# A change to a kernel

A Trainium2 kernel in raw Bass. Each change is traced through the code before it is run; then its result is given, and at the end why.

## The inputs

From the reference program:

~~~python
kernel_name = 'mk_adj_preln_d1_adj_r2_e262c9'
_drawn_inputs = setup_inputs
def setup_inputs(seed: int=0):
    np.random.seed(seed)
    _w = jnp.asarray
    def _rec_inputs():
        import jax
        import jax.numpy as jnp
        _gk = jax.random.key(seed)
        x = -0.0002422 + 1 * jax.random.normal(jax.random.fold_in(_gk, 1), (64, 128, 512), jnp.float32)
        _w = (1.0 + jnp.arange(128, dtype=jnp.float32)) ** (-0.5)
        _w = _w / _w.mean()
        _pij = jnp.clip(0.03125 * _w[:, None] * _w[None, :], 0.0, 1.0)
        _a = jax.random.uniform(jax.random.fold_in(_gk, 2), (64, 128, 128)) < _pij
        adj = _a.astype(jnp.int32)
        return (x, adj)
    x, adj = _rec_inputs()
    def _L0_gnn_setup():
        import jax, jax.numpy as jnp
        import numpy as np
        IN_DIM = 512
        OUT_DIM = 512
        BATCH = 128
        NUM_OBJS = 100
        key = jax.random.key(seed)
        k1, k2, k3, k4, k5 = jax.random.split(key, 5)
        stdv = 1.0 / np.sqrt(OUT_DIM)
        feature = jax.random.normal(k1, (BATCH, NUM_OBJS, IN_DIM), dtype=jnp.float32)
        graph = jax.random.randint(k2, (BATCH, NUM_OBJS, NUM_OBJS), 0, 2, dtype=jnp.int32)
        weight = jax.random.uniform(k3, (IN_DIM, OUT_DIM), dtype=jnp.float32, minval=-stdv, maxval=stdv)
        wq = jax.random.uniform(k4, (IN_DIM, OUT_DIM), dtype=jnp.float32, minval=-stdv, maxval=stdv)
        wk = jax.random.uniform(k5, (IN_DIM, OUT_DIM), dtype=jnp.float32, minval=-stdv, maxval=stdv)
        return {'feature': feature, 'graph': graph, 'weight': weight, 'wq': wq, 'wk': wk}
    _L0_gnn_all = _L0_gnn_setup()
    _L0_gnn_in = {k: v for k, v in _L0_gnn_all.items() if k in ('weight', 'wq', 'wk')}
    del _L0_gnn_all
    return {'x': x, 'adj': adj, 'L0_gnn_weight': _L0_gnn_in['weight'], 'L0_gnn_wq': _L0_gnn_in['wq'], 'L0_gnn_wk': _L0_gnn_in['wk']}
def setup_inputs(seed=0):
    import zlib
    import numpy as np
    out = dict(_drawn_inputs(seed))
    spreads = {}
    factors = {}
    for name, (base, spread) in spreads.items():
        noise = np.random.default_rng([zlib.crc32(name.encode()), seed]).standard_normal(out[name].shape)
        drawn = base * np.exp(spread * noise) if base else spread * noise
        out[name] = jnp.asarray(drawn.astype(out[name].dtype))
    for name, factor in factors.items():
        out[name] = (out[name] * factor).astype(out[name].dtype)
    return out
~~~

## The kernel

This version passes the check below. Parts that the changes do not touch are left out, as marked.

~~~python
import concourse.bass as bass
from concourse import mybir
from contextlib import ExitStack
def graph_attention_kernel(nc, x, adj, weight, wq, wk, out):
    F32, F16, BF16, I32 = mybir.dt.float32, mybir.dt.float16, mybir.dt.bfloat16, mybir.dt.int32
    ALU = mybir.AluOpType
    ACT = mybir.ActivationFunctionType
    AX = mybir.AxisListType
    B, N, D = x.shape
    K = D // N
    GB = 4
    G = B // GB
# ... lines 13 to 21 stand in the diff
    W_SHIFT = 12
    WARM = 7
    EPS = 1e-5
    H_SCALE = 2.0 ** 10
    W_TOP = 2.0 ** 13
    T_SCALE = 2.0 ** 15 / (H_SCALE * D * W_TOP)
# ... lines 28 to 31 left out
    def later(g):
        return not (isinstance(g, int) and g == 0)
    S1, S2, S3, S4 = range(4)
    T1, T2, T3, T4 = range(4)
    N_P1, N_P5, N_P2, N_P6, N_P7, N_P3, N_P4 = range(1, 8)
# ... lines 37 to 57 stand in the diff
    ctx = ExitStack()
    with ctx:
        def sb(name, shape, dt):
# ... lines 61 to 73 left out
        hT_hi = sb("hT_hi", [N, 2, 2 * GB, K, N], F16)
        hT_lo = sb("hT_lo", [N, 2, 2 * GB, K, N], F16)
        tT_hi = sb("tT_hi", [N, K, GB, N], F16)
        tT_lo = sb("tT_lo", [N, K, GB, N], F16)
# ... lines 78 to 81 left out
        p5_t, p5_v, c22_t, c22_v = (w_sb[:, k] for k in range(4))
        wt32 = sb("wt32", [N, 4, HK, HD], F32)
        w_hi = sb("w_hi", [N, K, D], F16)
        w_lo = sb("w_lo", [N, K, D], F16)
        m_hi = sb("m_hi", [N, K, D], F16)
        m_lo = sb("m_lo", [N, K, D], F16)
        wt_hi = sb("wt_hi", [N, 4, HK, HD], F16)
        wt_lo = sb("wt_lo", [N, 4, HK, HD], F16)
        mt_hi = sb("mt_hi", [N, 4, HK, HD], F16)
# ... lines 91 to 96 left out
        mt32 = sb("mt32", [N, 4, HK, HD], F32)
# ... lines 98 to 129 left out
        p_lo = sb("p_lo", [N, GB, N], F16)
        bank = [pb(f"bank{k}", [N, D], F32) for k in range(7)]
        s_bank = pb("s_bank", [N, GB, N], F32)
# ... lines 133 to 144 stand in the diff
        last_half = [bank[FREE][:, :HD], s_flat[:, :HD]]
        wT_bank = [bank[k][:].rearrange("p (k n) -> p k n", k=K) for k in (VB, VE, VA, TE)]
        top_bank = bank[FREE]
# ... lines 148 to 175 left out
        mt_summed = sem("mt_summed")
        mt_hi_made = sem("mt_hi_made")
        mt_split = sem("mt_split")
        whole_v = sem("whole_v")
        whole_t = sem("whole_t")
        t_filled = sem("t_filled")
        v_filled = sem("v_filled")
        t_copied = sem("t_copied")
        v_copied = sem("v_copied")
        t_summed = sem("t_summed")
        v_summed = sem("v_summed")
        t_hi = sem("t_hi")
        v_hi_made = sem("v_hi_made")
        t_split = sem("t_split")
        v_split = sem("v_split")
        out_filled = sem("out_filled")
        out_read = sem("out_read")
# ... lines 193 to 204 left out
        s_split = sem("s_split")
# ... lines 206 to 210 left out
        scores_filled = sem("scores_filled")
        max_found = sem("max_found")
        shift_made = sem("shift_made")
        scores_read = sem("scores_read")
# ... lines 215 to 218 left out
        p_split = sem("p_split")
# ... lines 220 to 223 left out
        def _(sp):
# ... lines 225 to 228 left out
            def transpose_mask(g):
# ... lines 230 to 233 left out
                sp.dma_start_transpose(maskT[:, s], mask[:, s].rearrange("p b m -> p (b m)")).then_inc(maskT_landed[s], 16)
            def transpose_first(b, n, landed):
                sp.wait_ge(h_hi_made, b + n)
                sp.dma_start_transpose(hT_hi[:, 0, b:b + n].rearrange("p b k n -> p (b k) n"),
                                       hn_hi[:, 0, b:b + n].rearrange("p b d -> p (b d)")).then_inc(landed, 16)
                sp.wait_ge(h_split, b + n)
                sp.dma_start_transpose(hT_lo[:, 0, b:b + n].rearrange("p b k n -> p (b k) n"),
                                       hn_lo[:, 0, b:b + n].rearrange("p b d -> p (b d)")).then_inc(landed, 16)
            def transpose_part(dst, src, s, f, landed):
                sp.dma_start_transpose(dst[:, s, f:f + GB].rearrange("p b k n -> p (b k) n"),
                                       src[:, s, f:f + GB].rearrange("p b d -> p (b d)")).then_inc(landed[s], 16)
# ... lines 245 to 252 stand in the diff
                transpose_part(hT_lo, hn_lo, g % 2, 0, hT_landed)
            def transpose_sums(g):
                sp.wait_ge(s_hi_made, sums(g, 4))
                transpose_part(hT_hi, hn_hi, g % 2, GB, sT_landed)
                sp.wait_ge(s_split, sums(g, 4))
                transpose_part(hT_lo, hn_lo, g % 2, GB, sT_landed)
            def store(g):
                for b in range(GB):
                    sp.wait_ge(out_read, GB * g + b + 1)
                    sp.dma_start(out_dram[:, g * GB + b:g * GB + b + 1, :],
                                 x_sb[:, g % UNROLL, b:b + 1]).then_inc(stored[g % UNROLL], 16)
            def period(g):
                if g + 1 < G:
                    transpose_h(g + 1)
                    transpose_sums(g + 1)
                store(g - 1)
                if g + 3 < G:
                    sp.wait_ge(stored[(g - 1) % UNROLL], 16 * GB * ((g - 1) // UNROLL + 1))
                    load_x(g + 3)
                if g + 1 < G:
                    transpose_mask(g + 1)
                if g + 3 < G:
                    load_adj(g + 3)
# ... lines 276 to 309 left out
        def _(pool):
# ... lines 311 to 330 left out
            def layernorm_scales(g):
                pool.wait_ge(meanvar_made, GB * g + GB)
                pool.wait_ge(h_made, GB * g)
                nc.gpsimd.tensor_tensor(var_eps[:], mean_var[:, :, 1], eps[:], ALU.add).then_inc(ln_step, 1)
                nc.gpsimd.tensor_tensor(neg_mean[:], mean_var[:, :, 0], minus_one[:], ALU.mult).then_inc(ln_step, 1)
                pool.wait_ge(ln_step, 4 * g + 6)
                nc.gpsimd.tensor_tensor(inv_std[:], var_eps[:], minus_half[:], ALU.pow).then_inc(ln_step, 1)
                pool.wait_ge(ln_step, 4 * g + 7)
                nc.gpsimd.tensor_tensor(rstd[:], inv_std[:], h_scale[:], ALU.mult).then_inc(ln_step, 1)
                pool.wait_ge(ln_step, 4 * g + 8)
                nc.gpsimd.tensor_tensor(shift[:], neg_mean[:], rstd[:], ALU.mult).then_inc(rstd_made, 1)
# ... lines 342 to 362 left out
            def sums_of_h(g, s):
                lo_of_h(g, s, 0)
                lo_of_h(g, s, 1)
                sum_s1(g)
                sum_s3(g)
                lo_of_h(g, s, 2)
                lo_of_h(g, s, 3)
                sum_s2(g)
                sum_s4(g)
            def lows_of_sums(g, s):
                for n, f in enumerate((S1, S3, S2, S4)):
                    lo_of_sum(g, s, n, f)
            def period(g, j):
                layernorm_scales(g + 2)
                sums_of_h(g + 2, j % 2)
                lows_of_sums(g + 2, j % 2)
# ... lines 379 to 385 left out
            nc.gpsimd.tensor_tensor(wt32[:, T1], w_sb[:, 0:HK, HD:], w_sb[:, 0:HK, :HD], ALU.subtract).then_inc(wt_summed, 1)
            nc.gpsimd.tensor_tensor(wt32[:, T3], w_sb[:, HK:, HD:], w_sb[:, 0:HK, HD:], ALU.subtract).then_inc(wt_summed, 1)
            layernorm_scales(1)
            pool.wait_ge(wt_summed, 1)
            nc.gpsimd.tensor_tensor(wt32[:, T2], w_sb[:, HK:, HD:], wt32[:, T1], ALU.subtract).then_inc(wt_summed, 1)
# ... lines 391 to 405 stand in the diff
            for g in REST:
                if g + 2 < G:
                    period(g, g)
# ... lines 409 to 411 left out
            pool.wait_ge(out_filled, GB * LAST)
            pool.wait_ge(last_p, 1)
            for b in (0, HG):
                pool.wait_ge(p_hi_made, GB * LAST + b + HG)
                nc.gpsimd.tensor_tensor(p_lo[:, b:b + HG], last_p32[:, b:b + HG], p_hi[:, b:b + HG],
                                        ALU.subtract).then_inc(p_split, HG)
# ... lines 418 to 420 left out
        @block.scalar
        def _(act):
            for r in (1, 3):
# ... lines 424 to 430 stand in the diff
                    act.wait_ge(s_made, sums(g, 0))
                nc.scalar.activation(h[:, b], x_sb[:, s, b], ACT.Relu, bias=shift[:, b:b + 1],
                                     scale=rstd[:, b:b + 1]).then_inc(h_made, 1)
            def hi_of_h(g, s, b, turns=0):
# ... lines 435 to 438 left out
                nc.scalar.activation(hn_hi[:, s, b], h[:, b], ACT.Copy).then_inc(h_hi_made, 1)
            def hi_of_sum(g, s, n, f):
                act.wait_ge(s_made, sums(g, n + 1))
                nc.scalar.activation(hn_hi[:, s, GB + f].rearrange("p (b d) -> p b d", b=HG), s32[:, f],
                                     ACT.Copy).then_inc(s_hi_made, 1)
            def t_quadrant(p, q):
                return tT_hi[:, HK * q:HK * (q + 1), HG * p:HG * (p + 1), :]
            def v_quadrant(p, q):
                return v_hi[:, HG * p:HG * (p + 1), HD * q:HD * (q + 1)]
            def t_view(src):
                return src.rearrange("p (c b n) -> p c b n", c=HK, b=HG)
            def v_view(src):
                return src.rearrange("p (b d) -> p b d", b=HG)
# ... lines 452 to 459 stand in the diff
                nc.scalar.activation(p5_t, bank[TE][:], ACT.Copy).then_inc(t_copied, 1)
            def copy_p1_v(g):
                act.wait_ge(v_filled, made_v(g, N_P1))
                act.wait_ge(v_split, 4 * g)
                nc.scalar.activation(bank[VB][:], bank[VA][:], ACT.Copy).then_inc(v_copied, 1)
            def copy_p5_v(g):
                act.wait_ge(v_filled, made_v(g, N_P5))
                nc.scalar.activation(p5_v, bank[VE][:], ACT.Copy).then_inc(v_copied, 1)
            def hi_of_t11(g):
                act.wait_ge(scores_filled, g)
                act.wait_ge(t_filled, made(g, N_P2))
                nc.scalar.activation(t_quadrant(0, 0), t_view(bank[TA][:]), ACT.Copy, scale=T_SCALE).then_inc(t_hi, 1)
            def hi_of_t22(g):
                act.wait_ge(t_summed, done(g, 2))
                nc.scalar.activation(t_quadrant(1, 1), t_view(c22_t), ACT.Copy, scale=T_SCALE).then_inc(t_hi, 1)
            def hi_of_t12(g):
                act.wait_ge(t_filled, made(g, N_P3))
                nc.scalar.activation(t_quadrant(0, 1), t_view(bank[TE][:]), ACT.Copy, scale=T_SCALE).then_inc(t_hi, 1)
            def hi_of_t21(g):
                act.wait_ge(t_filled, made(g, N_P4))
                nc.scalar.activation(t_quadrant(1, 0), t_view(bank[TB][:]), ACT.Copy, scale=T_SCALE).then_inc(t_hi, 1)
            def hi_of_v11(g):
                act.wait_ge(out_filled, GB * g)
# ... lines 483 to 489 stand in the diff
                nc.scalar.activation(v_quadrant(0, 1), v_view(bank[VE][:]), ACT.Copy, scale=T_SCALE).then_inc(v_hi_made, 1)
            def hi_of_v21(g):
                act.wait_ge(v_filled, made_v(g, N_P4))
                nc.scalar.activation(v_quadrant(1, 0), v_view(bank[VB][:]), ACT.Copy, scale=T_SCALE).then_inc(v_hi_made, 1)
            def exponentials(g):
                act.wait_ge(shift_made, g + 1)
                if later(g):
                    act.wait_ge(p_split, GB * g)
                    act.wait_ge(sum_scaled, g)
# ... lines 499 to 514 stand in the diff
                if later(g):
                    act.wait_ge(out_filled, GB * g)
                for b in graphs:
                    nc.scalar.activation(p_hi[:, b], exps[:, b], ACT.Copy, scale=row_inv[:, b:b + 1]).then_inc(p_hi_made, 1)
            def period(i, j, nxt2=True):
                g = i * UNROLL + j
                s2 = (j + 2) % UNROLL
                def hi_of_h2(b):
                    hi_of_h(g + 2, j % 2, b, turn(i, j))
                copy_p1_t(g)
# ... lines 525 to 534 stand in the diff
                if nxt2:
                    normalise_h(g + 2, s2, 0)
                    normalise_h(g + 2, s2, 1)
                    hi_of_h2(0)
                    normalise_h(g + 2, s2, 2)
# ... lines 540 to 573 left out
            for k in range(K):
                nc.scalar.activation(w_hi[:, k], w_sb[:, k], ACT.Copy, scale=w_scale[:]).then_inc(w_hi_made, 1)
            act.wait_ge(scale_step, 5)
            for k in range(K):
                act.wait_ge(m_filled, k + 1)
                nc.scalar.activation(m_hi[:, k], M_BANK[k], ACT.Copy, scale=m_scale[:]).then_inc(m_hi_made, 1)
            for k in range(K - 1):
                copy_m(k)
            for b in range(GB):
                normalise_h(1, 1, b)
                if b > 0:
# ... lines 585 to 648 stand in the diff
            for g in REST:
                period(g // UNROLL, g % UNROLL, nxt2=g + 2 < G)
            copy_p1_t(LAST)
            exponentials(LAST - 1)
            copy_p5_t(LAST)
# ... lines 654 to 676 left out
        def _(vec):
# ... lines 678 to 689 left out
            def lo_of_t(g, n, src, p, q):
                vec.wait_ge(t_hi, 4 * g + n + 1)
                nc.vector.scalar_tensor_tensor(t_quadrant(tT_lo, p, q), src.rearrange("p (c b n) -> p c b n", c=HK, b=HG),
                                               T_SCALE, t_quadrant(tT_hi, p, q), ALU.mult, ALU.subtract).then_inc(t_split, 1)
            def lo_of_v(g, n, src, p, q):
                vec.wait_ge(v_hi_made, 4 * g + n + 1)
                nc.vector.scalar_tensor_tensor(v_quadrant(v_lo, p, q), src.rearrange("p (b d) -> p b d", b=HG),
                                               T_SCALE, v_quadrant(v_hi, p, q), ALU.mult, ALU.subtract).then_inc(v_split, 1)
            def sum_x_t(g):
                vec.wait_ge(t_filled, made(g, N_P6))
                vec.wait_ge(t_copied, done(g, 2))
                nc.vector.tensor_tensor(bank[TE][:], bank[TB][:], p5_t, ALU.add).then_inc(t_summed, 1)
            def sum_c22_t(g):
                vec.wait_ge(t_filled, made(g, N_P7))
# ... lines 704 to 710 stand in the diff
                nc.vector.tensor_tensor(c22_v, bank[VB][:], p5_v, ALU.add).then_inc(v_summed, 1)
            def make_mask(g, s, loads):
                vec.wait_ge(adj_loaded[s], 16 * loads)
                if not isinstance(g, int) or g > 1:
                    vec.wait_ge(maskT_landed[s], 16 * (loads - 1))
                nc.vector.tensor_scalar(mask[:, s], adj_sb[:, s], 0.0, None, ALU.not_equal).then_inc(mask_made, 1)
            def softmax_shift(g, s, loads):
                vec.wait_ge(scores_filled, g + 1)
# ... lines 719 to 723 left out
                vec.wait_ge(scores_read, g + 1)
# ... lines 725 to 728 left out
            def softmax_sum(g):
                vec.wait_ge(exp_made, GB * g + GB)
                nc.vector.tensor_scalar(row_sum_s[:], row_sum[:], 1.0 / P_SCALE, None,
                                        ALU.mult).then_inc(sum_scaled, 1)
                vec.wait_ge(sum_scaled, g + 1)
# ... lines 734 to 741 stand in the diff
            def residual(g, s, b):
                vec.wait_ge(out_filled, GB * g + b + 1)
                nc.vector.scalar_tensor_tensor(x_sb[:, s, b], out_bank(g)[b], out_unscale[:], x_sb[:, s, b],
                                               ALU.mult, ALU.add).then_inc(out_read, 1)
            def period(i, j, nxt=True, nxt2=True):
# ... lines 747 to 770 left out
                lo_of_v(g, 0, bank[VA][:], 0, 0)
                sum_c22_v(g)
                lo_of_t(g, 1, c22_t, 1, 1)
                lo_of_t(g, 2, bank[TE][:], 0, 1)
                lo_of_t(g, 3, bank[TB][:], 1, 0)
# ... lines 776 to 788 stand in the diff
                    vec.wait_ge(x0_loaded[b // HG], 16)
                nc.vector.bn_stats(raw_stats[:, b], x_sb[:, 0, b]).then_inc(stats_taken, 1)
                vec.wait_ge(stats_taken, b + 1)
                mean_variance(0, b)
            def stats_all(g, s, b):
                stats(g, s, 1, b)
                vec.wait_ge(stats_taken, GB * g + b + 1)
                mean_variance(g, b)
            def lo_of_wt(f):
                vec.wait_ge(wt_hi_made, f + 1)
                nc.vector.scalar_tensor_tensor(wt_lo[:, f], wt32[:, f], w_scale[:], wt_hi[:, f], ALU.mult,
                                               ALU.subtract).then_inc(wt_split, 1)
            def lo_of_mt(f):
                vec.wait_ge(mt_hi_made, f + 1)
                nc.vector.tensor_tensor(mt_lo[:, f], mt32[:, f], mt_hi[:, f], ALU.subtract).then_inc(mt_split, 1)
# ... lines 804 to 849 left out
            for k in range(K):
                vec.wait_ge(m_hi_made, k + 1)
                nc.vector.scalar_tensor_tensor(m_lo[:, k], M_BANK[k], m_scale[:], m_hi[:, k], ALU.mult,
                                               ALU.subtract).then_inc(m_split, 1)
            make_mask(0, 0, 1)
# ... lines 855 to 907 stand in the diff
            for g in REST:
                period(g // UNROLL, g % UNROLL, nxt=g + 1 < G, nxt2=g + 2 < G)
            softmax_shift(LAST - 1, (LAST - 1) % 2, (LAST - 1) // 2 + 1)
            softmax_sum(LAST - 1)
            lo_of_p(LAST - 1)
# ... lines 913 to 938 left out
        def _(pe):
# ... lines 940 to 947 left out
            def product_t(s, n, dst, first):
# ... lines 949 to 951 left out
                for c in range(HK):
                    o = dst[:, c * HD:(c + 1) * HD].rearrange("p (b n) -> p b n", b=HG)
                    cols = slice(c * N, (c + 1) * N)
                    for k in range(HK):
# ... lines 956 to 958 left out
                        last = nc.tensor.matmul(o, bl[:, k, cols], ah[:, :, k], start=False, stop=k == HK - 1,
                                                skip_group_check=True)
                last.then_inc(t_filled, 1)
            def product_v(s, n, dst, first):
# ... lines 963 to 965 left out
                for r in range(HG):
                    o = dst[:, r * HD:(r + 1) * HD]
                    for k in range(HK):
# ... lines 969 to 971 left out
                        last = nc.tensor.matmul(o, al[:, r, k], bh[:, k], start=False, stop=k == HK - 1,
                                                skip_group_check=True)
                last.then_inc(v_filled, 1)
            def scores(g, s, quadrants=True):
                for b in range(GB):
                    if b % HG == 0:
                        pe.wait_ge(t_split, 4 * g + (3 if quadrants and b == 0 else 4))
                    o = s_bank[:, b]
                    for k in range(K):
                        nc.tensor.matmul(o, hT_hi[:, s, b, k], tT_hi[:, k, b], start=k == 0, stop=False)
                        nc.tensor.matmul(o, hT_hi[:, s, b, k], tT_lo[:, k, b], start=False, stop=False)
                        last = nc.tensor.matmul(o, hT_lo[:, s, b, k], tT_hi[:, k, b], start=False, stop=k == K - 1)
                last.then_inc(scores_filled, 1)
            def product_out(g, b):
                dst = out_bank(g)[b]
                nc.tensor.matmul(dst, p_hi[:, b], v_hi[:, b], start=True, stop=False)
                nc.tensor.matmul(dst, p_hi[:, b], v_lo[:, b], start=False, stop=False)
                nc.tensor.matmul(dst, p_lo[:, b], v_hi[:, b], start=False, stop=True).then_inc(out_filled, 1)
            def outs(g):
                pe.wait_ge(p_split, GB * g + GB)
                product_out(g, 0)
                pe.wait_ge(scores_read, g + 1)
                product_out(g, 1)
                pe.wait_ge(t_split, 4 * g + 5)
# ... lines 996 to 1034 stand in the diff
            def transpose_wk(r):
                pe.wait_ge(wk_loaded[r], 16)
                for k in range(K):
                    last = nc.tensor.transpose(wT_bank[r][:, k], wk_sb[:, r, k * N:(k + 1) * N], ident[:])
                last.then_inc(wkT_filled, 1)
            def transpose_wq(r):
# ... lines 1041 to 1045 left out
                for k in range(K):
                    last = nc.tensor.transpose(wT_bank[r % 2][:, k], wq_sb[:, r, k * N:(k + 1) * N], ident[:])
                last.then_inc(wqT_filled, 1)
            def product_m(c, ks=range(K)):
                pe.wait_ge(wkT_copied, K)
                pe.wait_ge(wqT_copied, c + 1)
                for k in ks:
                    last = nc.tensor.matmul(M_BANK[c], wqT[:, k, c], wkT[:, k], start=k == 0,
# ... lines 1054 to 1074 stand in the diff
            zeros = alpha[:, 0:HG].rearrange("p b n -> p (b n)").bitcast(F16)
            for k in range(WARM):
                nc.tensor.matmul(top_bank[:], zeros[:, :N], zeros, start=True, stop=True)
# ... lines 1078 to 1090 left out
            pe.wait_ge(consts_made, 5)
            nc.tensor.matmul(top_bank[:, N:N + 3], ones[:], top_diag[:], start=True, stop=True).then_inc(top_filled, 1)
            product_m(2, range(1, K))
# ... lines 1094 to 1138 stand in the diff
            product_t(s, N_P1, bank[TA][:], True)
            pe.wait_ge(sT_landed[s], 2 * 16 * turns)
            product_t(s, N_P5, bank[TE][:], True)
            pe.wait_ge(v_split, GB * LAST)
            product_v(s, N_P1, bank[VA][:], True)
            pe.wait_ge(t_copied, done(LAST, 1))
# ... lines 1145 to 1147 left out
            pe.wait_ge(t_summed, done(LAST, 1))
            product_t(s, N_P7, bank[TB][:], False)
            product_t(s, N_P3, bank[TE][:], False)
            pe.wait_ge(t_summed, done(LAST, 2))
            product_t(s, N_P4, bank[TB][:], False)
# ... lines 1153 to 1165 stand in the diff
                pe.wait_ge(p_split, GB * LAST + (HG if b < HG else GB))
                pe.wait_ge(v_split, GB * LAST + (3 if b < HG else 4))
                if b < GB - 1:
                    product_out(LAST, b)
            for f in range(2):
                dst, cols = last_half[f], slice(HD * f, HD * (f + 1))
                nc.tensor.matmul(dst, p_hi[:, b], v_hi[:, b, cols], start=True, stop=False)
                nc.tensor.matmul(dst, p_hi[:, b], v_lo[:, b, cols], start=False, stop=False)
                nc.tensor.matmul(dst, p_lo[:, b], v_hi[:, b, cols], start=False, stop=True).then_inc(out_filled, 1)
# ... lines 1175 to 1191 left out
~~~

## The check

Each version is built for the chip and then run in the instruction-level simulator with its race detector on. The run must end, and the outputs must be finite and agree with the reference within bounds. A version can fail by a data race, a semaphore race, a deadlock, NaN or inf, wrong values, a read of memory that it has not written, or a refusal by the build. The simulator fills memory that was never written with NaN and refuses most reads of bytes that still belong to an earlier tile. The race detector takes semaphore waits and drains, with what follows from them, as order. Queue order serves between TensorE's matmuls and transposes, except in the row-tile case below; on another engine it does not order a compute instruction's write after an earlier compute instruction's read, whatever the distance. It also counts as data races, when nothing orders them, two engines on one PSUM bank and 32-partition quadrant, reads included; two matmuls from different row tiles of one tiling mode into one bank and quadrant; and two Pool instructions in which different Q7 cores both read or both write the same 16 partitions, the cores being counted from each operand's start partition. A wait on an engine's compute instruction covers its earlier compute instructions. Most reads of SBUF or PSUM bytes last written under another tensor's name are refused, padding included.

## Change 1, to the kernel above

~~~diff
--- before.py
+++ after.py
@@ -13,9 +13,8 @@
     HG, HD, HK = GB // 2, D // 2, K // 2
     UNROLL = 4
     LAST = G - 1
-    FIRST = 2
-    FIRST_V = 1
-    LOOPED = FIRST + 1
+    FIRST = 1
+    LOOPED = FIRST + 2
     TURNS = (LAST - 2 - LOOPED) // UNROLL
     REST = range(LOOPED + TURNS * UNROLL, LAST)
     SCALE_STEPS = 7
@@ -37,21 +36,17 @@
     OPERANDS = {N_P1: ((0, 0), (0, 0)), N_P2: ((0, 1), (1, 0)), N_P3: (S4, (1, 1)), N_P4: ((1, 1), T4),
                 N_P5: (S1, T1), N_P6: (S2, T2), N_P7: (S3, T3)}
     def made(g, n):
+        if isinstance(g, int) and g == FIRST and n in (N_P2, N_P5):
+            n = N_P2 + N_P5 - n
         return 7 * g + (n - 7 * FIRST)
     def made_v(g, n):
-        if isinstance(g, int) and g == FIRST_V and n in (N_P2, N_P5):
-            n = N_P2 + N_P5 - n
         if isinstance(g, int) and g == LAST and n in (N_P2, N_P6):
             n = N_P2 + N_P6 - n
-        return 7 * g + (n - 7 * FIRST_V)
+        return made(g, n)
     def done(g, n):
         return 2 * g + (n - 2 * FIRST)
-    def done_v(g, n):
-        return 2 * g + (n - 2 * FIRST_V)
     def sums(g, n):
-        return 4 * g + (n - 4 * FIRST_V)
-    def whole(g, n):
-        return 4 * g + n
+        return 4 * g + (n - 4 * FIRST)
     x_dram = x.rearrange("b n d -> n b d")
     adj_dram = adj.rearrange("b n m -> n b m")
     out_dram = out.rearrange("b n d -> n b d")
@@ -133,12 +128,8 @@
         s_flat = s_bank[:].rearrange("p b n -> p (b n)")
         TA, TB, TE, VA, VB, VE, FREE = range(7)
         M_BANK = [bank[k][:] for k in range(K)]
-        V0_BANK = [bank[VB][:], bank[VE][:], bank[FREE][:], bank[TA][:]]
-        def t_bank(g):
-            return [bank[k][:] for k in (TB, TE, FREE, TA)] if g == 1 else M_BANK
+        V0_BANK = [bank[VB][:], bank[VE][:], bank[FREE][:], bank[VE][:]]
         def out_bank(g):
-            if isinstance(g, int) and g == 0:
-                return [s_flat, bank[VE][:], bank[TB][:], bank[TE][:]]
             if isinstance(g, int) and g == LAST:
                 return [bank[TB][:], bank[TE][:], bank[TA][:], bank[FREE][:]]
             return [bank[FREE][:], s_flat, bank[TA][:], bank[FREE][:]]
@@ -245,8 +236,6 @@
             def transpose_h(g):
                 if g >= 2:
                     sp.wait_ge(scores_filled, g - 1)
-                if g == FIRST_V + 2:
-                    sp.wait_ge(v_filled, made_v(g - 2, N_P4))
                 sp.wait_ge(h_hi_made, GB * (g + 1))
                 transpose_part(hT_hi, hn_hi, g % 2, 0, hT_landed)
                 sp.wait_ge(h_split, GB * (g + 1))
@@ -391,15 +380,12 @@
             pool.wait_ge(wt_summed, 3)
             nc.gpsimd.tensor_tensor(wt32[:, T4], w_sb[:, HK:, :HD], wt32[:, T2], ALU.subtract).then_inc(wt_summed, 1)
             sums_of_h(1, 1)
+            lows_of_sums(1, 1)
             layernorm_scales(2)
-            lows_of_sums(1, 1)
-            pool.wait_ge(s_split, sums(2, 0))
             sums_of_h(2, 0)
             lows_of_sums(2, 0)
-            layernorm_scales(3)
-            sums_of_h(3, 1)
-            lows_of_sums(3, 1)
             period(FIRST, FIRST)
+            period(FIRST + 1, FIRST + 1)
             with pool.Fori(0, TURNS) as i:
                 for j in range(LOOPED, LOOPED + UNROLL):
                     period(i * UNROLL + j, j)
@@ -424,7 +410,7 @@
                 act.dma_start(wk_sb[:, r], wk[r * N:(r + 1) * N, :]).then_inc(wk_loaded[r], 16)
             def normalise_h(g, s, b):
                 act.wait_ge(rstd_made, 1 if isinstance(g, int) and g == 0 and b < HG else g + 2)
-                if isinstance(g, int) and g <= FIRST_V:
+                if isinstance(g, int) and g <= 1:
                     if g > 0:
                         act.wait_ge(h_split, GB * (g - 1) + b + 1)
                 else:
@@ -452,8 +438,6 @@
             def copy_p1_t(g):
                 act.wait_ge(t_filled, made(g, N_P1))
                 act.wait_ge(t_split, 4 * g)
-                if isinstance(g, int) and g == FIRST:
-                    act.wait_ge(out_read, GB - 1)
                 nc.scalar.activation(bank[TB][:], bank[TA][:], ACT.Copy).then_inc(t_copied, 1)
             def copy_p5_t(g):
                 act.wait_ge(t_filled, made(g, N_P5))
@@ -483,7 +467,7 @@
                 act.wait_ge(v_filled, made_v(g, N_P2))
                 nc.scalar.activation(v_quadrant(0, 0), v_view(bank[VA][:]), ACT.Copy, scale=T_SCALE).then_inc(v_hi_made, 1)
             def hi_of_v22(g):
-                act.wait_ge(v_summed, done_v(g, 2))
+                act.wait_ge(v_summed, done(g, 2))
                 nc.scalar.activation(v_quadrant(1, 1), v_view(c22_v), ACT.Copy, scale=T_SCALE).then_inc(v_hi_made, 1)
             def hi_of_v12(g):
                 act.wait_ge(v_filled, made_v(g, N_P3))
@@ -499,16 +483,12 @@
                 for b in range(GB):
                     nc.scalar.activation(exps[:, b], alpha[:, b], ACT.Exp, bias=shift_max[:, b:b + 1], scale=s_unscale[:],
                                          accum_out=row_sum[:, b:b + 1]).then_inc(exp_made, 1)
-            def hi_of_whole_v(g, b):
-                act.wait_ge(whole_v, whole(g, b + 1))
-                if later(g):
-                    act.wait_ge(out_filled, GB * g)
+            def hi_of_whole_v(b):
+                act.wait_ge(whole_v, b + 1)
                 nc.scalar.activation(v_hi[:, b], V0_BANK[b], ACT.Copy, scale=T_SCALE).then_inc(v_hi_made, 1)
-            def hi_of_whole_t(g, c):
-                act.wait_ge(whole_t, whole(g, c + 1))
-                if later(g):
-                    act.wait_ge(scores_filled, g)
-                nc.scalar.activation(tT_hi[:, c], t_bank(g)[c].rearrange("p (b n) -> p b n", b=GB), ACT.Copy,
+            def hi_of_whole_t(c):
+                act.wait_ge(whole_t, c + 1)
+                nc.scalar.activation(tT_hi[:, c], M_BANK[c].rearrange("p (b n) -> p b n", b=GB), ACT.Copy,
                                      scale=T_SCALE).then_inc(t_hi, 1)
             def hi_of_p(g, graphs=range(GB)):
                 act.wait_ge(inv_made, g + 1)
@@ -525,10 +505,10 @@
                 exponentials(g - 1)
                 copy_p5_t(g)
                 copy_p1_v(g)
-                if isinstance(g, int) and g == FIRST:
+                if isinstance(g, int) and g == FIRST + 1:
                     hi_of_sum(3, 1, 2, S2)
                 copy_p5_v(g)
-                if isinstance(g, int) and g == FIRST:
+                if isinstance(g, int) and g == FIRST + 1:
                     hi_of_sum(3, 1, 3, S4)
                 hi_of_p(g - 1)
                 hi_of_t11(g)
@@ -585,64 +565,70 @@
                     hi_of_h(1, 1, b - 1)
             hi_of_h(1, 1, GB - 1)
             copy_m(K - 1)
-            hi_of_whole_t(0, 0)
-            hi_of_whole_v(0, 0)
-            hi_of_whole_v(0, 1)
-            hi_of_whole_t(0, 1)
-            hi_of_whole_v(0, 2)
+            hi_of_whole_t(0)
+            hi_of_whole_v(0)
+            hi_of_whole_v(1)
+            hi_of_whole_t(1)
+            hi_of_whole_v(2)
             act.wait_ge(wt_summed, 4)
             for f in range(2):
                 nc.scalar.activation(wt_hi[:, f], wt32[:, f], ACT.Copy, scale=w_scale[:]).then_inc(wt_hi_made, 1)
-            hi_of_whole_t(0, 2)
+            hi_of_whole_t(2)
             hi_of_sum(1, 1, 0, S1)
             hi_of_sum(1, 1, 1, S3)
             for f in range(2, 4):
                 nc.scalar.activation(wt_hi[:, f], wt32[:, f], ACT.Copy, scale=w_scale[:]).then_inc(wt_hi_made, 1)
-            hi_of_whole_t(0, 3)
+            hi_of_whole_t(3)
             hi_of_sum(1, 1, 2, S2)
             hi_of_sum(1, 1, 3, S4)
+            def hi_of_mt(f):
+                act.wait_ge(mt_summed, 4)
+                nc.scalar.activation(mt_hi[:, f], mt32[:, f], ACT.Copy).then_inc(mt_hi_made, 1)
+            hi_of_whole_v(3)
+            hi_of_mt(0)
+            hi_of_mt(1)
             normalise_h(2, 2, 0)
+            copy_p1_t(1)
             normalise_h(2, 2, 1)
-            hi_of_whole_v(0, 3)
+            copy_p1_v(1)
+            exponentials(0)
             act.wait_ge(hT0_landed[0], 2 * 16)
             hi_of_h(2, 0, 0)
+            hi_of_t11(1)
+            hi_of_p(0)
             act.wait_ge(hT0_landed[1], 2 * 16)
             hi_of_h(2, 0, 1)
+            copy_p5_t(1)
             normalise_h(2, 2, 2)
-            normalise_h(2, 2, 3)
             act.wait_ge(hT0_landed[2], 2 * 16)
             hi_of_h(2, 0, 2)
+            normalise_h(2, 2, 3)
             hi_of_h(2, 0, 3)
-            exponentials(0)
-            hi_of_p(0)
-            hi_of_whole_t(1, 0)
-            act.wait_ge(mt_summed, 4)
-            for f in range(4):
-                nc.scalar.activation(mt_hi[:, f], mt32[:, f], ACT.Copy).then_inc(mt_hi_made, 1)
-            hi_of_whole_t(1, 1)
+            copy_p5_v(1)
+            hi_of_mt(2)
+            hi_of_mt(3)
             hi_of_sum(2, 0, 0, S1)
             hi_of_sum(2, 0, 1, S3)
-            hi_of_whole_t(1, 2)
-            hi_of_whole_t(1, 3)
+            hi_of_v11(1)
+            hi_of_t22(1)
             hi_of_sum(2, 0, 2, S2)
             hi_of_sum(2, 0, 3, S4)
-            copy_p1_v(1)
-            hi_of_v11(1)
+            hi_of_t12(1)
+            hi_of_t21(1)
+            hi_of_v22(1)
             normalise_h(3, 3, 0)
-            copy_p5_v(1)
+            hi_of_v12(1)
             hi_of_h(3, 1, 0, turn(0, 1))
             normalise_h(3, 3, 1)
+            hi_of_v21(1)
             hi_of_h(3, 1, 1)
             normalise_h(3, 3, 2)
             hi_of_h(3, 1, 2)
             normalise_h(3, 3, 3)
             hi_of_h(3, 1, 3)
-            hi_of_v22(1)
-            hi_of_v12(1)
-            hi_of_v21(1)
             hi_of_sum(3, 1, 0, S1)
             hi_of_sum(3, 1, 1, S3)
-            period(0, FIRST)
+            period(0, FIRST + 1)
             with act.Fori(0, TURNS) as i:
                 for j in range(LOOPED, LOOPED + UNROLL):
                     period(i + j // UNROLL, j % UNROLL)
@@ -704,7 +690,7 @@
                 nc.vector.tensor_tensor(c22_t, bank[TB][:], p5_t, ALU.add).then_inc(t_summed, 1)
             def sum_x_v(g):
                 vec.wait_ge(v_filled, made_v(g, N_P6))
-                vec.wait_ge(v_copied, done_v(g, 2))
+                vec.wait_ge(v_copied, done(g, 2))
                 nc.vector.tensor_tensor(bank[VE][:], bank[VB][:], p5_v, ALU.add).then_inc(v_summed, 1)
             def sum_c22_v(g):
                 vec.wait_ge(v_filled, made_v(g, N_P7))
@@ -734,8 +720,8 @@
                 if later(g):
                     vec.wait_ge(p_hi_made, GB * g)
                 nc.vector.reciprocal(row_inv[:], row_sum_s[:]).then_inc(inv_made, 1)
-            def lo_of_p(g):
-                for b in range(GB):
+            def lo_of_p(g, graphs=range(GB)):
+                for b in graphs:
                     vec.wait_ge(p_hi_made, GB * g + b + 1)
                     nc.vector.scalar_tensor_tensor(p_lo[:, b], exps[:, b], row_inv[:, b:b + 1], p_hi[:, b], ALU.mult,
                                                    ALU.subtract).then_inc(p_split, 1)
@@ -776,13 +762,13 @@
                 lo_of_v(g, 1, c22_v, 1, 1)
                 lo_of_v(g, 2, bank[VE][:], 0, 1)
                 lo_of_v(g, 3, bank[VB][:], 1, 0)
-            def lo_of_whole_v(g, b):
-                vec.wait_ge(v_hi_made, GB * g + b + 1)
+            def lo_of_whole_v(b):
+                vec.wait_ge(v_hi_made, b + 1)
                 nc.vector.scalar_tensor_tensor(v_lo[:, b], V0_BANK[b], T_SCALE, v_hi[:, b], ALU.mult,
                                                ALU.subtract).then_inc(v_split, 1)
-            def lo_of_whole_t(g, c):
-                vec.wait_ge(t_hi, K * g + c + 1)
-                nc.vector.scalar_tensor_tensor(tT_lo[:, c], t_bank(g)[c].rearrange("p (b n) -> p b n", b=GB), T_SCALE,
+            def lo_of_whole_t(c):
+                vec.wait_ge(t_hi, c + 1)
+                nc.vector.scalar_tensor_tensor(tT_lo[:, c], M_BANK[c].rearrange("p (b n) -> p b n", b=GB), T_SCALE,
                                                tT_hi[:, c], ALU.mult, ALU.subtract).then_inc(t_split, 1)
             def stats_first(b):
                 if b % HG == 0:
@@ -855,53 +841,56 @@
             make_mask(1, 1, 1)
             for b in range(GB):
                 stats_all(2, 2, b)
-            lo_of_whole_t(0, 0)
-            lo_of_whole_v(0, 0)
-            lo_of_whole_v(0, 1)
-            lo_of_whole_t(0, 1)
-            lo_of_whole_v(0, 2)
+            lo_of_whole_t(0)
+            lo_of_whole_v(0)
+            lo_of_whole_v(1)
+            lo_of_whole_t(1)
+            lo_of_whole_v(2)
             lo_of_wt(0)
-            lo_of_wt(1)
-            lo_of_whole_t(0, 2)
-            lo_of_whole_t(0, 3)
+            lo_of_whole_t(2)
             vec.wait_ge(m_copied, K)
             nc.vector.tensor_tensor(mt32[:, T1], m32[:, 0:HK, HD:], m32[:, 0:HK, :HD], ALU.subtract).then_inc(mt_summed, 1)
             nc.vector.tensor_tensor(mt32[:, T3], m32[:, HK:, HD:], m32[:, 0:HK, HD:], ALU.subtract).then_inc(mt_summed, 1)
             vec.wait_ge(mt_summed, 1)
             nc.vector.tensor_tensor(mt32[:, T2], m32[:, HK:, HD:], mt32[:, T1], ALU.subtract).then_inc(mt_summed, 1)
+            lo_of_whole_t(3)
             vec.wait_ge(mt_summed, 3)
             nc.vector.tensor_tensor(mt32[:, T4], m32[:, HK:, :HD], mt32[:, T2], ALU.subtract).then_inc(mt_summed, 1)
+            lo_of_whole_v(3)
             vec.wait_ge(scale_step, SCALE_STEPS)
             softmax_shift(0, 0, 1)
-            lo_of_whole_v(0, 3)
-            lo_of_wt(2)
+            lo_of_mt(0)
+            lo_of_mt(1)
             softmax_sum(0)
-            lo_of_p(0)
-            lo_of_whole_t(1, 0)
-            lo_of_whole_t(1, 1)
+            lo_of_t(1, 0, bank[TA][:], 0, 0)
+            lo_of_p(0, range(HG))
+            sum_x_t(1)
+            lo_of_p(0, range(HG, GB))
+            lo_of_wt(1)
+            sum_x_v(1)
             stats_all(3, 3, 0)
-            lo_of_whole_t(1, 2)
             stats_all(3, 3, 1)
-            lo_of_whole_t(1, 3)
+            lo_of_mt(2)
+            sum_c22_t(1)
             residual(0, 0, 0)
+            lo_of_v(1, 0, bank[VA][:], 0, 0)
             residual(0, 0, 1)
             stats_all(3, 3, 2)
-            stats_all(3, 3, 3)
             residual(0, 0, 2)
             residual(0, 0, 3)
-            lo_of_wt(3)
-            lo_of_v(1, 0, bank[VA][:], 0, 0)
-            sum_x_v(1)
-            lo_of_mt(0)
-            lo_of_mt(1)
-            make_mask(2, 0, 2)
-            lo_of_mt(2)
+            lo_of_wt(2)
             sum_c22_v(1)
             lo_of_mt(3)
+            lo_of_t(1, 1, c22_t, 1, 1)
+            stats_all(3, 3, 3)
+            lo_of_t(1, 2, bank[TE][:], 0, 1)
+            lo_of_wt(3)
+            lo_of_t(1, 3, bank[TB][:], 1, 0)
             lo_of_v(1, 1, c22_v, 1, 1)
             lo_of_v(1, 2, bank[VE][:], 0, 1)
             lo_of_v(1, 3, bank[VB][:], 1, 0)
-            period(0, FIRST)
+            make_mask(2, 0, 2)
+            period(0, FIRST + 1)
             with vec.Fori(0, TURNS) as i:
                 for j in range(LOOPED, LOOPED + UNROLL):
                     period(i + j // UNROLL, j % UNROLL)
@@ -996,39 +985,32 @@
                 product_out(g, 2)
                 pe.wait_ge(out_read, GB * g + 1)
                 product_out(g, 3)
-            def first_use(g, f):
-                if g == FIRST:
-                    pe.wait_ge(mt_split, f + 1)
             def period(i, j):
                 g = i * UNROLL + j
                 s = j % 2
                 pe.wait_ge(hT_landed[s], 2 * 16 * turn(i, j))
                 product_t(s, N_P1, bank[TA][:], True)
                 pe.wait_ge(sT_landed[s], 2 * 16 * turn(i, j))
-                first_use(g, T1)
                 product_t(s, N_P5, bank[TE][:], True)
                 pe.wait_ge(v_split, 4 * g)
                 product_v(s, N_P1, bank[VA][:], True)
                 product_v(s, N_P5, bank[VE][:], True)
                 pe.wait_ge(t_copied, done(g, 1))
                 product_t(s, N_P2, bank[TA][:], False)
-                first_use(g, T2)
                 product_t(s, N_P6, bank[TB][:], False)
-                pe.wait_ge(v_copied, done_v(g, 1))
+                pe.wait_ge(v_copied, done(g, 1))
                 product_v(s, N_P2, bank[VA][:], False)
                 product_v(s, N_P6, bank[VB][:], False)
                 outs(g - 1)
                 pe.wait_ge(t_summed, done(g, 1))
-                first_use(g, T3)
                 product_t(s, N_P7, bank[TB][:], False)
-                pe.wait_ge(v_summed, done_v(g, 1))
+                pe.wait_ge(v_summed, done(g, 1))
                 product_v(s, N_P7, bank[VB][:], False)
                 product_t(s, N_P3, bank[TE][:], False)
                 pe.wait_ge(t_summed, done(g, 2))
-                first_use(g, T4)
                 product_t(s, N_P4, bank[TB][:], False)
                 product_v(s, N_P3, bank[VE][:], False)
-                pe.wait_ge(v_summed, done_v(g, 2))
+                pe.wait_ge(v_summed, done(g, 2))
                 product_v(s, N_P4, bank[VB][:], False)
                 pe.wait_ge(out_read, GB * g - 2)
                 scores(g, s)
@@ -1054,21 +1036,21 @@
                                             stop=k == K - 1)
                 if k == K - 1:
                     last.then_inc(m_filled, 1)
-            def whole_product_v(g, b):
-                s, dst = g % 2, V0_BANK[b]
+            def whole_product_v(b):
+                dst = V0_BANK[b]
                 for k in range(K):
-                    if g == 0 and b == 0:
+                    if b == 0:
                         pe.wait_ge(w_split, k + 1)
-                    nc.tensor.matmul(dst, hT_hi[:, s, b, k], w_hi[:, k], start=k == 0, stop=False)
-                    nc.tensor.matmul(dst, hT_hi[:, s, b, k], w_lo[:, k], start=False, stop=False)
-                    last = nc.tensor.matmul(dst, hT_lo[:, s, b, k], w_hi[:, k], start=False, stop=k == K - 1)
+                    nc.tensor.matmul(dst, hT_hi[:, 0, b, k], w_hi[:, k], start=k == 0, stop=False)
+                    nc.tensor.matmul(dst, hT_hi[:, 0, b, k], w_lo[:, k], start=False, stop=False)
+                    last = nc.tensor.matmul(dst, hT_lo[:, 0, b, k], w_hi[:, k], start=False, stop=k == K - 1)
                 last.then_inc(whole_v, 1)
-            def whole_product_t(g, c):
-                s, cols = g % 2, slice(c * N, (c + 1) * N)
+            def whole_product_t(c):
+                s, cols = 0, slice(c * N, (c + 1) * N)
                 for k in range(K):
-                    nc.tensor.matmul(t_bank(g)[c], m_hi[:, k, cols], hT_hi[:, s, 0:GB, k], start=k == 0, stop=False)
-                    nc.tensor.matmul(t_bank(g)[c], m_hi[:, k, cols], hT_lo[:, s, 0:GB, k], start=False, stop=False)
-                    last = nc.tensor.matmul(t_bank(g)[c], m_lo[:, k, cols], hT_hi[:, s, 0:GB, k], start=False,
+                    nc.tensor.matmul(M_BANK[c], m_hi[:, k, cols], hT_hi[:, s, 0:GB, k], start=k == 0, stop=False)
+                    nc.tensor.matmul(M_BANK[c], m_hi[:, k, cols], hT_lo[:, s, 0:GB, k], start=False, stop=False)
+                    last = nc.tensor.matmul(M_BANK[c], m_lo[:, k, cols], hT_hi[:, s, 0:GB, k], start=False,
                                             stop=k == K - 1)
                 last.then_inc(whole_t, 1)
             pe.wait_ge(alpha_zeroed, 1)
@@ -1094,45 +1076,49 @@
             product_m(3)
             for b in range(GB - 1):
                 pe.wait_ge(hT0_landed[b], 2 * 16)
-                whole_product_v(0, b)
+                whole_product_v(b)
             pe.wait_ge(m_split, K)
             for c in range(K):
                 pe.wait_ge(m_copied, c + 1)
-                whole_product_t(0, c)
-            pe.wait_ge(t_split, 1)
-            whole_product_v(0, GB - 1)
+                whole_product_t(c)
+            pe.wait_ge(v_split, HG)
+            whole_product_v(GB - 1)
             scores(0, 0, quadrants=False)
             pe.wait_ge(hT_landed[1], 2 * 16)
-            for c in range(K - 1):
-                whole_product_t(1, c)
-            pe.wait_ge(v_split, GB)
-            whole_product_t(1, K - 1)
+            product_t(1, N_P1, bank[TA][:], True)
             product_v(1, N_P1, bank[VA][:], True)
-            pe.wait_ge(p_split, GB)
-            pe.wait_ge(scores_read, 1)
-            product_out(0, 0)
-            product_out(0, 1)
-            for b in range(HG, GB):
-                pe.wait_ge(t_split, K + b - 1)
-                product_out(0, b)
-            pe.wait_ge(v_copied, done_v(1, 1))
+            pe.wait_ge(t_copied, done(1, 1))
+            product_t(1, N_P2, bank[TA][:], False)
+            pe.wait_ge(v_copied, done(1, 1))
             product_v(1, N_P2, bank[VA][:], False)
             pe.wait_ge(sT_landed[1], 2 * 16)
+            pe.wait_ge(mt_split, T1 + 1)
+            product_t(1, N_P5, bank[TE][:], True)
+            pe.wait_ge(mt_split, T2 + 1)
+            product_t(1, N_P6, bank[TB][:], False)
+            pe.wait_ge(v_split, GB)
             pe.wait_ge(wt_split, T1 + 1)
-            pe.wait_ge(out_read, HG)
             product_v(1, N_P5, bank[VE][:], True)
+            pe.wait_ge(t_summed, done(1, 1))
+            pe.wait_ge(mt_split, T3 + 1)
+            product_t(1, N_P7, bank[TB][:], False)
             pe.wait_ge(wt_split, T2 + 1)
             product_v(1, N_P6, bank[VB][:], False)
-            scores(1, 1, quadrants=False)
-            pe.wait_ge(v_summed, done_v(1, 1))
+            outs(0)
+            product_t(1, N_P3, bank[TE][:], False)
+            pe.wait_ge(v_summed, done(1, 1))
             pe.wait_ge(wt_split, T3 + 1)
             product_v(1, N_P7, bank[VB][:], False)
+            pe.wait_ge(t_summed, done(1, 2))
+            pe.wait_ge(mt_split, T4 + 1)
+            product_t(1, N_P4, bank[TB][:], False)
             product_v(1, N_P3, bank[VE][:], False)
-            pe.wait_ge(v_summed, done_v(1, 2))
+            pe.wait_ge(v_summed, done(1, 2))
             pe.wait_ge(wt_split, T4 + 1)
             product_v(1, N_P4, bank[VB][:], False)
-            pe.wait_ge(out_read, GB)
-            for g in range(FIRST, LAST):
+            pe.wait_ge(out_read, GB - 2)
+            scores(1, 1)
+            for g in range(FIRST + 1, LAST):
                 period(g // UNROLL, g % UNROLL)
             s, turns = LAST % 2, turn(LAST // UNROLL, LAST % UNROLL)
             pe.wait_ge(hT_landed[s], 2 * 16 * turns)
@@ -1153,13 +1139,13 @@
             outs(LAST - 1)
             pe.wait_ge(out_read, GB * LAST - 2)
             scores(LAST, s)
-            pe.wait_ge(v_copied, done_v(LAST, 1))
+            pe.wait_ge(v_copied, done(LAST, 1))
             product_v(s, N_P6, bank[VB][:], False)
             product_v(s, N_P2, bank[VA][:], False)
-            pe.wait_ge(v_summed, done_v(LAST, 1))
+            pe.wait_ge(v_summed, done(LAST, 1))
             product_v(s, N_P7, bank[VB][:], False)
             product_v(s, N_P3, bank[VE][:], False)
-            pe.wait_ge(v_summed, done_v(LAST, 2))
+            pe.wait_ge(v_summed, done(LAST, 2))
             product_v(s, N_P4, bank[VB][:], False)
             pe.wait_ge(out_read, GB * LAST)
             for b in range(GB):
~~~

### Trace

1. The diff, hunk by hunk.
 - Constants: `FIRST = 1`, `LOOPED = FIRST + 2` (still 3); `FIRST_V` goes.
 - Counts: `made` swaps P2 and P5 for group 1. `made_v` builds on it, `done_v` and `whole` go, and `sums` keeps its value.
 - Banks: `V0_BANK` becomes VB, VE, FREE, VE. `t_bank` goes, and so does `out_bank(0)`'s special case.
 - SP: one `v_filled` wait in `transpose_h` goes.
 - Pool: the start-up is reordered and one `s_split` wait goes.
 - ACT: group 1's whole-T conversions become quadrant work, and `hi_of_mt` is spread out. An `out_read` wait leaves `copy_p1_t`.
 - DVE: `lo_of_p` takes a range, and the start-up is reordered with `lo_of_mt`, `lo_of_wt`, `sum_x_t` and `sum_x_v` interleaved.
 - PE: `first_use` goes. Group 1's seven T products join its seven V products in a handwritten order with `mt_split` and `wt_split` waits. The loop starts at `FIRST + 1` = 2.

2. Counts. `made(1, P1)` = 7+1-7 = 1. For P2, n becomes 2+3-3 = 2, giving 2. For P5, n becomes 3, giving 3. P6, P7, P3, P4 give 4, 5, 6, 7. PE issues group 1's T products as P1, P2, P5, P6, P7, P3, P4 and its V products in the same order, so both match. For group 2, `made(2, P1)` = 8, and `done(2, 1)` = 3 follows two increments by group 1. Middle groups add 7 and 2 per turn. The last group keeps its P2/P6 swap for V.

3. Whole products of group 0. `whole_product_v(0..2)` fill VB, VE and FREE; `whole_product_t(0..3)` fill TA, TB, TE and VA. Does `whole_product_v(3)` overwrite VE while it is being read? `pe.wait_ge(v_split, HG)` needs 2, the second being `lo_of_whole_v(1)`, which itself waits for `v_hi_made` 2. Both readers of VE have then finished.

4. Group 1's first banks. `scores(0, 0, quadrants=False)` waits for `t_split` 4, so TA, TB, TE and VA have been read before P1 starts. `copy_p1_t(1)` needs `t_filled` 1 and `t_split` 4 and copies TA to TB. P6 of T later adds onto TB with start=False. The Trainium skill, under PSUM, states that ScalarE writes leave the written bits alone and a matmul without the clear adds where a bit is set. `whole_product_t(1)` set TB's bits over all 512 columns, and `whole_product_v(0)` set VB's. The accumulation is sound.

5. VE for P5 of V: `pe.wait_ge(v_split, GB)` = 4 covers the reading of `whole_product_v(3)`. `copy_p1_v(1)` also asks for 4, met by `lo_of_whole_v(3)`, which DVE issues before `softmax_shift(0, 0, 1)`. That closes.

6. Pool: the wait `s_split, sums(2, 0)` guarded `s32` against group 2's sums. `layernorm_scales(2)` now stands between `lows_of_sums(1, 1)` and `sums_of_h(2, 0)`, and its `pool.wait_ge(ln_step, 4 * g + 6)` waits for Pool instructions issued after those lows. A wait on an engine's compute instruction covers its earlier compute instructions, so the removed wait is replaced.

7. SP: the removed `transpose_h` wait on V P4 protected slot 1 of `hT` for group 3. There `sp.wait_ge(scores_filled, g - 1)` asks for 2. `scores(1, 1)` now comes after all of group 1's products on PE, so the wait covers those reads.

8. The new weight waits. PE, after P5 of V:
 - `pe.wait_ge(t_summed, done(1, 1))` = 1
 - `pe.wait_ge(mt_split, T3 + 1)`, where `T1, T2, T3, T4 = range(4)`, so T3 = 2 and the value is 3
 - `product_t(1, N_P7, ...)`
 - `pe.wait_ge(wt_split, T2 + 1)` = 2
 - `product_v(1, N_P6, bank[VB][:], False)`
 Who raises `mt_split` to 3? `lo_of_mt` adds 1 each time, so it must be the third call, `lo_of_mt(2)`.

9. DVE order: `lo_of_mt(0)`, `lo_of_mt(1)`, `softmax_sum(0)`, `lo_of_t(1, 0, ...)`, `lo_of_p(0, range(HG))`, `sum_x_t(1)`, `lo_of_p(0, range(HG, GB))`, `lo_of_wt(1)`, `sum_x_v(1)`, `stats_all(3, 3, 0)`, `stats_all(3, 3, 1)`, `lo_of_mt(2)`. `sum_x_t(1)` needs `t_filled` 4 (P6 of T, needing only `mt_split` 2) and `t_copied` 2 from ACT's `copy_p5_t(1)`; both arrive. Next, `sum_x_v(1)` waits at `vec.wait_ge(v_filled, made_v(g, N_P6))` = 4.

10. What is `v_filled` then? P1, P2 and P5 of V give 3; the fourth is P6 of V. PE issues it behind the wait for `mt_split` 3. DVE can reach `lo_of_mt(2)` only after `sum_x_v(1)`. The cycle is PE at `mt_split` 3 → `lo_of_mt(2)` → DVE at `v_filled` 4 → P6 of V → PE.

11. Can anything break the cycle? The Trainium skill, on the TensorE, gives matmuls as staying in program order, with only weight loads pulled ahead; VectorE's queue is strict FIFO. `whole_product_v` increments `whole_v`, not `v_filled`. The printed `mt_split` increment is in `lo_of_mt`, whose operand `mt32` is formed in the printed DVE lines, so unprinted earlier lines cannot supply the third. The removed order had `first_use` in group 2, after all four `lo_of_mt` calls, so no such cycle stood there.

12. ACT is not to blame: `hi_of_mt(2)` follows `copy_p5_v(1)`, which needs only `v_filled` 3. ACT then stops later, at `hi_of_t22(1)`, for want of `t_summed` 2.

13. Weighing: the bank, count and Pool changes close. The PE–DVE cycle over `mt_split` 3 and `v_filled` 4 depends on no timing and is met on every schedule in group 1. The forecast is a deadlock.

Verdict before the run: it deadlocks (chance of passing: 3 in 100).

### Result

The version deadlocked.

~~~text
DeadlockException: Deadlock detected!
simulate(): machine quiescent with 42 timeline(s) still parked — deadlock:
  core 0 I-100: parked on SemWait { wait: SyncWait { sync_type: semaphore, id: 171, ant_name: Some("s_hi_made"), wait_mode: sem_ge_imm, wait_value: Some(8), wait_reg: None }, receive_overhead_ns: 0 }
  core 0 I-1119: parked on SemWait { wait: SyncWait { sync_type: semaphore, id: 158, ant_name: Some("out_filled"), wait_mode: sem_ge_imm, wait_value: Some(4), wait_reg: None }, receive_overhead_ns: 4 }
  core 0 I-2178: parked on SemWait { wait: SyncWait { sync_type: semaphore, id: 149, ant_name: Some("v_filled"), wait_mode: sem_ge_imm, wait_value: Some(4), wait_reg: None }, receive_overhead_ns: 11 }
  core 0 I-3419: parked on SemWait { wait: SyncWait { sync_type: semaphore, id: 145, ant_name: Some("mt_split"), wait_mode: sem_ge_imm, wait_value: Some(3), wait_reg: None }, receive_overhead_ns: 29 }
~~~

## Trying a fix

Steps 8 to 10 found it: I-3419 is parked on `mt_split` 3, I-2178 on `v_filled` 4, namely PE before P7 of T and DVE in `sum_x_v(1)`. A repair must raise `mt_split` before that DVE wait; moving `lo_of_mt(2)` keeps PE's new order.

~~~diff
--- before.py
+++ after.py
@@ -868,8 +868,8 @@
             lo_of_p(0, range(HG, GB))
             lo_of_wt(1)
+            lo_of_mt(2)
             sum_x_v(1)
             stats_all(3, 3, 0)
             stats_all(3, 3, 1)
-            lo_of_mt(2)
             sum_c22_t(1)
             residual(0, 0, 0)
~~~

`lo_of_mt(2)` needs `mt_hi_made` 3, which ACT gives after `copy_p5_v(1)`, needing only `v_filled` 3. P7 of T and P6 of V can then run, and `sum_x_v(1)` ends. Later, `lo_of_wt(2)` precedes `sum_c22_v(1)`, and `lo_of_mt(3)` needs no product still held back by `mt_split` 4. No count changes. The remaining risk is a race in the reordered start-up that the deadlock hid, perhaps behind left-out waits; passing is likelier. Chance of passing: 80 in 100.

The patched version passed the check.

The pass confirms that `lo_of_mt(2)` ahead of `sum_x_v(1)` opens the cycle and that the reordered start-up hides no second fault from the check; the patched version was not run on a chip. The patch cures the fault. It gives up some freedom on DVE: `sum_x_v(1)` and two `stats_all` calls now stand behind `mt_hi_made` 3. Issuing P6 of V ahead of PE's `mt_split` 3 wait would also open it (not run), so the sentence before the run that a repair must raise `mt_split` before that DVE wait is too strong.

## Why change 1 failed

The rule comes from the code's queue order and semaphore counts: an in-order engine cannot supply an increment queued behind a wait that needs it. Before the change group 1 used whole T products, so its P6 of V waited on no `mt_split` count. The `first_use` waits stood in group 2, where all four `lo_of_mt` calls came earlier on DVE. By the Trainium skill's TensorE page, VectorE is strict FIFO and matmuls keep program order, so a chip would hang too (not run).

The trace in hindsight. The forecast was right. Steps 8 to 10 decided it and hold.

Step 12 is false where it says ACT "stops later, at `hi_of_t22(1)`, for want of `t_summed` 2". `hi_of_v11(1)` comes first and waits for `out_filled` 4 × 1 = 4, which `outs(0)`, behind the blocked P6, never supplies; the message shows that wait.

The cycle rested on no left-out line. The failing run stopped in group 1, so it does not settle all of the closings in steps 3 to 7: PE did get past the wait of step 5, while step 7 concerns group 3. The patched version leaves the lines of those steps as they are and passed the check.

To carry over. When work is reordered on two in-order engines, check for each new wait that the increment it needs is issued before any instruction on the other engine that waits for work queued behind that wait.
